# A change to a kernel

A Trainium2 kernel in raw Bass. Each change is traced through the code before it is run; then its result is given, and at the end why.

## The inputs

From the reference program:

~~~python
kernel_name = 'mk_metaformer_d4_conv_nchw512_r4_eb0edb'
~~~

The reference program's inputs, by name, type and shape:

~~~text
x: float32 [8, 128, 16, 16]
L0_conv_bias: float32 [128]
L0_conv_up_filter: float32 [12]
L0_conv_down_filter: float32 [12]
L0_ffn_Wg: float32 [128, 8]
L0_ffn_W1: float32 [8, 128, 512]
L0_ffn_b1: float32 [8, 512]
L0_ffn_W2: float32 [8, 512, 128]
L0_ffn_b2: float32 [8, 128]
L1_conv_qkv_w: float32 [384, 128, 1, 1]
L1_conv_agg_dw_w: float32 [384, 1, 5, 5]
L1_conv_agg_pw_w: float32 [384, 8, 1, 1]
L1_conv_proj_w: float32 [128, 256, 1, 1]
L1_conv_bn_gamma: float32 [128]
L1_conv_bn_beta: float32 [128]
L1_conv_bn_mean: float32 [128]
L1_conv_bn_var: float32 [128]
L1_ffn_Ins_tk: float32 [1, 16, 128]
L1_ffn_gate_w: float32 [128, 8]
L1_ffn_expert_w: float32 [8, 128, 128]
L1_ffn_expert_b: float32 [8, 128]
L1_ffn_gamma_w: float32 [8, 128]
L1_ffn_beta_w: float32 [8, 128, 128]
L1_ffn_rmod_w: float32 [128, 8]
L2_conv_w_in: float32 [256, 128]
L2_conv_b_in: float32 [256]
L2_conv_dw_w: float32 [224, 1, 7, 7]
L2_conv_dw_b: float32 [224]
L2_conv_pw0_w: float32 [64, 32]
L2_conv_pw0_b: float32 [64]
L2_conv_pw1_w: float32 [128, 64]
L2_conv_pw1_b: float32 [128]
L2_conv_w_out: float32 [128, 128]
L2_conv_b_out: float32 [128]
L2_ffn_pos_w: float32 [128, 1, 3]
L2_ffn_pos_b: float32 [128]
L2_ffn_qkv_w: float32 [384, 128]
L2_ffn_qkv_b: float32 [384]
L2_ffn_wo_w: float32 [128, 128]
L2_ffn_wo_b: float32 [128]
L3_conv_aux_matrix: float32 [64, 64]
L3_ffn_router: float32 [128, 8]
L3_ffn_shared_gate: float32 [128, 64]
L3_ffn_shared_up: float32 [128, 64]
L3_ffn_shared_down: float32 [64, 128]
L3_ffn_W_gate: float32 [8, 128, 64]
L3_ffn_W_up: float32 [8, 128, 64]
L3_ffn_W_down: float32 [8, 64, 128]
~~~

## The kernel

This version passes the check below. Parts that the changes do not touch are left out, as marked.

~~~python
import numpy as np
import concourse.bass as bass
from concourse import mybir
from contextlib import ExitStack
B, C, HW = 8, 128, 256
SIDE = 16
P = 128
SLOTS = 2
IMGS = 2
PASSES = B // (SLOTS * IMGS)
TILES = IMGS * HW // P
N = IMGS * HW
E = 8
# ... lines 14 to 19 left out
def _up_halves(m):
    lo, hi = max(0, -(-(ROWS_M * m - 11) // 2)), min(SIDE - 1, (ROWS_M * m + 2) // 2)
    return [h for h in (0, 1) if lo <= 8 * h + 7 and hi >= 8 * h]
UP_PARTS = [(m, h) for m in range(M_UP) for h in _up_halves(m)]
DOWN_PARTS = [(h, k) for h in (0, 1) for k in range(M_UP)
# ... lines 25 to 32 stand in the diff
N_UP = 3 * UP
N_DN = 8 * len(DOWN_PARTS) + SIDE
PACKS = {
    "first": [("ident", (P,)), ("tap_no", (N_UP + N_DN,)), ("taps", (2 * TAPS,)), ("conv_bias", (C,)),
# ... lines 37 to 56 left out
def metaformer(nc, a, stop=99):
# ... lines 58 to 61 left out
    AX = mybir.AxisListType
    ctx = ExitStack()
    with ctx:
        def sb(name, shape, dt=F32):
            return ctx.enter_context(nc.sbuf_tensor(name, shape, dt))
        def S(name):
            return ctx.enter_context(nc.semaphore(name))
        M = [ctx.enter_context(nc.psum_tensor(f"M{i}", [P, 512], F32)) for i in range(6)]
        TR = [ctx.enter_context(nc.psum_tensor(f"TR{i}", [P, 512], F32)) for i in range(2)]
        W = {}
# ... lines 72 to 83 left out
        ident, taps, conv_bias = W["ident"], W["taps"], W["conv_bias"]
        pick, Wg0, b1, W1, W2 = W["pick"], W["Wg0"], W["b1"], W["W1"], W["W2"]
        Wqkv1, dw1, pw1T, proj, headmask1 = W["Wqkv1"], W["dw1"], W["pw1T"], W["proj"], W["headmask1"]
        bn, ins, modw, exp_bT = W["bn"], W["ins"], W["modw"], W["exp_bT"]
        Wg1, Wexp = W["Wg1"], W["Wexp"]
# ... lines 89 to 105 left out
        w5 = sb("w5", [P, 3, L1_PE, P])
        w7 = sb("w7", [P, 2, L2_PE, P])
# ... lines 108 to 113 left out
        modb = sb("modb", [P, 16])
        btd = sb("btd", [P, E])
        bt = sb("bt", [E, C])
        X = [sb(f"X{s}", [P, TILES, C]) for s in range(SLOTS)]
        XT = [sb(f"XT{s}", [P, TILES, C]) for s in range(SLOTS)]
        XN = [sb(f"XN{s}", [P, N]) for s in range(SLOTS)]
# ... lines 120 to 123 left out
        lnrs = [sb(f"lnrs{s}", [P, TILES]) for s in range(SLOTS)]
        rt = [sb(f"rt{s}", [P, 8, TILES, E]) for s in range(SLOTS)]
# ... lines 126 to 132 stand in the diff
            o = at_[0]
            at_[0] += n
            assert at_[0] <= ARENA, at_[0]
# ... lines 136 to 140 left out
        picked = arena[:, 0:TAPS * (N_UP + N_DN)]
        beta_w = arena[:, 12288:12288 + E * C].rearrange("p (e c) -> p e c", e=E)
# ... lines 143 to 150 stand in the diff
        Q1 = [piece(512) for _ in range(SLOTS)]
        Q2 = [piece(512) for _ in range(SLOTS)]
        KVC = [[piece(512) for _ in range(2)] for _ in range(SLOTS)]
        KV = [[piece(TILES * 260, "p (t c) -> p t c", t=TILES) for _ in range(2)] for _ in range(SLOTS)]
        KM = [piece(2 * IMGS * 144, "p (g j c) -> p g j c", g=2, j=IMGS) for _ in range(SLOTS)]
# ... lines 156 to 159 left out
        at_[0] = 0
        P7 = [[piece(IMGS * L2_W * L2_W, "p (b y x) -> p b y x", b=IMGS, y=L2_W) for _ in range(2)]
              for _ in range(SLOTS)]
        A7 = [piece(512, "p (b y x) -> p b y x", b=IMGS, y=SIDE) for _ in range(2)]
# ... lines 164 to 170 left out
        at_[0] = 0
# ... lines 172 to 176 left out
        LG = [piece(512) for _ in range(3)]
# ... lines 178 to 189 left out
        at_[0] = 0
        HS = [piece(512) for _ in range(SLOTS)]
        HQ = [piece(512) for _ in range(SLOTS)]
        H1 = [piece(512) for _ in range(SLOTS)]
        H2 = [piece(512) for _ in range(SLOTS)]
        H3 = [piece(512) for _ in range(SLOTS)]
        hst = [sb(f"hst{s}", [P, 9, IMGS]) for s in range(SLOTS)]
        at_[0] = 0
# ... lines 198 to 235 left out
        logits_done = S("logits_done")
        router_shifted = S("router_shifted")
        router_exp = S("router_exp")
        comb_ready = S("comb_ready")
# ... lines 240 to 244 left out
        ffn_added = S("ffn_added")
        qkv_done = S("qkv_done")
        qkv_padded = S("qkv_padded")
# ... lines 248 to 256 left out
        dw5_acc = S("dw5_acc")
        dw5_done = S("dw5_done")
        dw5_out = S("dw5_out")
# ... lines 260 to 268 left out
        x_shifted = S("x_shifted")
        x_added = S("x_added")
        eo_done = S("eo_done")
        eo_added = S("eo_added")
        eb_done = S("eb_done")
        fused_done = S("fused_done")
        fused_padded = S("fused_padded")
        dw7_acc = S("dw7_acc")
        dw7_done = S("dw7_done")
        dw7_out = S("dw7_out")
# ... lines 279 to 307 left out
        had_copied = S("had_copied")
# ... lines 309 to 351 left out
        def _(pool):
            def link(ins):
                steps[0] += 1
                ins.then_inc(pool_step, 1)
                pool.wait_ge(pool_step, steps[0])
# ... lines 357 to 374 left out
            def ln_pow(p, n, slots=range(SLOTS)):
                for s in slots:
                    pool.wait_ge(ln_var, ln_index(n, s))
                    g.tensor_tensor(lnrs[s][:], lnve[s][:], mhalf[:], ALU.pow).then_inc(ln_rstd, 1)
# ... lines 379 to 384 left out
            with pool.Fori(0, PASSES) as p:
# ... lines 386 to 393 left out
                if stop >= 1:
# ... lines 395 to 401 left out
                    for i in range(2):
                        for t in range(L2_PE):
                            o = L2_TAPS - L2_PE + t
                            last = g.tensor_scalar(w7[:, i, t, :], ident[:], dw2[:, i, o:o + 1],
# ... lines 406 to 416 stand in the diff
                    ln_pow(p, 2, [1])
                    pool.wait_ge(later_in, 32)
                    pool.wait_ge(act_setup, 4)
                    for s in range(SLOTS):
# ... lines 421 to 423 left out
                        last.then_inc(x_shifted, 1)
# ... lines 425 to 452 left out
                if stop >= 5:
# ... lines 454 to 474 left out
                    for c in range(UNITS):
# ... lines 476 to 480 left out
                        g.tensor_tensor(PR[c % 2], E1[c % 2], E2[c % 2], ALU.subtract).then_inc(pr_ready, 1)
                        if c == 27 and stop >= 6:
                            ln_pow(p, 6, [0])
                    if stop >= 6:
                        ln_pow(p, 6, [1])
                if stop >= 6:
                    for s in range(SLOTS):
# ... lines 488 to 495 stand in the diff
        def _(act):
            A = nc.scalar.activation
# ... lines 498 to 504 left out
            A(modr[:], TR[0][0:16, 0:16], ACT.Copy).then_inc(act_setup, 1)
            act.wait_ge(pe_setup, 2)
            A(modb[:], TR[1][:, 0:16], ACT.Copy).then_inc(act_setup, 1)
            act.wait_ge(pe_setup, 5)
            A(bnrow[:].rearrange("p g c -> p (g c)"), M[0][:, 0:256], ACT.Copy).then_inc(act_setup, 1)
            A(bt[:], M[1][0:E, 0:C], ACT.Copy).then_inc(act_setup, 1)
            def ln_copy(p, n, s):
                act.wait_ge(xt_turned, ln_index(n, s) - 2)
                A(XN[s][:], TR[s][:], ACT.Copy).then_inc(xn_ready, 1)
            def router_act(p, r, s):
                act.wait_ge(router_shifted, 2 * r + s + 1)
                A(rt[s][:, 1], rt[s][:, 0], ACT.Exp).then_inc(router_exp, 1)
            def comb_copy(p, r, s):
                act.wait_ge(comb_turned, 2 * r + s + 1)
                A(combT[s][:], TR[s][0:E, :], ACT.Copy).then_inc(combT_ready, 1)
            with act.Fori(0, PASSES) as p:
                for s in range(SLOTS):
                    act.wait_ge(x_turned, s + 1)
                    A(X[s][:].rearrange("p t c -> p (t c)"), TR[s][:], ACT.Copy).then_inc(x_in, 1)
# ... lines 524 to 530 left out
                            .then_inc(up_gained, 1)
                if stop >= 1:
# ... lines 533 to 538 stand in the diff
                            c = 32 * s + i
                            e = c // 4
# ... lines 541 to 546 left out
                if stop >= 2:
# ... lines 548 to 551 left out
                    for s in range(SLOTS):
# ... lines 553 to 560 left out
                        for h in range(2):
                            act.wait_ge(kvpx_done, 2 * s + h + 1)
                            src = M[3 + h][:].rearrange("p (t c) -> p t c", t=2)
# ... lines 564 to 567 left out
                    def products5(k):
                        s, i = divmod(k, 3)
                        for t in range(L1_POOL):
                            dy, dx = divmod(L1_DVE + t, 5)
# ... lines 572 to 585 left out
                    for k in range(7):
                        if k < 6:
                            products5(k)
                        if k > 0:
                            act.wait_ge(dw5_done, k)
                            s, i = divmod(k - 1, 3)
                            dst = [Q2[s], KVC[s][0], KVC[s][1]][i]
                            A(dst, M[[5, 0, 1][i]][:], ACT.Copy if i == 2 else ACT.Relu).then_inc(dw5_out, 1)
# ... lines 594 to 601 left out
                            act.wait_ge(o_turned, 2 * s + g + 1)
                            A(OC[s][g], M[4 + g][:], ACT.Copy).then_inc(o_ready, 1)
# ... lines 604 to 609 stand in the diff
                if stop >= 4:
                    act.wait_ge(borders7, 1)
                    for s in range(SLOTS):
                        ln_copy(p, 4, s)
                    for s in range(SLOTS):
                        for i in range(2):
                            act.wait_ge(fused_done, 3 * s + i + 1)
                            n = P if i == 0 else 96
                            A(P7[s][i][0:n, :, L2_PAD:L2_PAD + SIDE, L2_PAD:L2_PAD + SIDE],
                              M[4 + i][0:n, :].rearrange("p (b y x) -> p b y x", b=IMGS, y=SIDE),
                              ACT.Identity, bias=bin_[0:n, i:i + 1]).then_inc(fused_padded, 1)
                        act.wait_ge(fused_done, 3 * s + 3)
                        A(PA[s][64:96, :], M[3][64:96, :], ACT.Identity, bias=bpa[64:96, :])\
                            .then_inc(fused_padded, 1)
                    def products7(k):
                        s, i = divmod(k, 2)
                        m = P if i == 1 else 96
                        for t in range(L2_POOL):
                            dy, dx = divmod(L2_DVE + t, 7)
# ... lines 629 to 707 left out
                if stop >= 6:
                    for s in range(SLOTS):
                        ln_copy(p, 6, s)
                    for s in range(SLOTS):
                        act.wait_ge(had_done, s + 1)
                        A(HS[s], M[2 + s][:], ACT.Copy).then_inc(had_copied, 1)
                        for j in range(IMGS):
                            last = A(HQ[s][:, 256 * j:256 * j + 256], M[2 + s][:, 256 * j:256 * j + 256],
                                     ACT.Square, accum_out=hst[s][:, 0, j:j + 1])
                        last.then_inc(had_sq, 1)
# ... lines 718 to 723 stand in the diff
                            c = 5 * s + i
                            n = P if i < 4 else 64
# ... lines 726 to 730 left out
                for s in range(SLOTS):
                    act.wait_ge(xf_turned, s + 1)
                    A(XC[s].rearrange("p b n -> p (b n)"), TR[s][:], ACT.Copy).then_inc(xf_ready, 1)
                next_pass(act, "act")
        @block.vector
        def _(dve):
            v = nc.vector
            steps = [0]
            def link(ins):
                steps[0] += 1
                ins.then_inc(dve_step, 1)
                dve.wait_ge(dve_step, steps[0])
            def mark(ins):
                steps[0] += 1
                ins.then_inc(dve_step, 1)
# ... lines 746 to 751 stand in the diff
                for t in range(TAPS):
                    k = mark(v.tensor_scalar(picked[:, (lo * TAPS + t * n):(lo * TAPS + t * n + n)],
                                             W["tap_no"][:, lo:lo + n], float(t),
                                             taps[:, f * TAPS + t:f * TAPS + t + 1], ALU.is_equal, ALU.mult))
                after(k)
                dst = filt[:, lo:lo + n]
# ... lines 758 to 765 left out
            v.tensor_scalar(bndiag[:, 1, :], ident[:], bncol[:, 0:1], None, ALU.mult).then_inc(dve_setup, 1)
# ... lines 767 to 777 left out
            def ln_stats(n, s):
                for t in range(TILES):
                    k = mark(v.bn_stats(lnst[s][:, t, :], X[s][:, t, :]))
                for t in range(TILES):
                    after(k - TILES + 1 + t)
                    k2 = mark(v.bn_aggr(lnmv[s][:, t, :], lnst[s][:, t, :]))
                after(k2)
                v.tensor_scalar(lnve[s][:], lnmv[s][:, :, 1], LN_EPS[n], None, ALU.add).then_inc(ln_var, 1)
            def ln_apply(n, s):
                dve.wait_ge(ln_rstd, ln_index(n, s))
                for t in range(TILES):
                    last = v.tensor_scalar(XT[s][:, t, :], X[s][:, t, :], lnmv[s][:, t, 0:1], lnrs[s][:, t:t + 1],
                                           ALU.subtract, ALU.mult)
                last.then_inc(xt_ready, 1)
# ... lines 792 to 831 stand in the diff
                dve.sem_clear(dve_step)
                steps[0] = 0
            new_steps()
# ... lines 835 to 841 stand in the diff
                        dve.wait_ge(up_done, c + 1)
# ... lines 843 to 851 left out
                for s in range(SLOTS):
                    dve.wait_ge(down_done, s + 1)
                    xv = X[s][:].rearrange("p (j h) c -> p h j c", h=2)
                    v.tensor_tensor(xv, xv, M[3 + s][:].rearrange("p (h j c) -> p h j c", h=2, j=IMGS),
# ... lines 856 to 866 stand in the diff
                            dve.wait_ge(ffn_down_done, c + 1)
                            if e > 0:
                                dve.wait_ge(ffn_added, c)
                            else:
                                dve.wait_ge(comb_ready, s + 1)
                            if e < E:
                                bank = M[[3, 5][(8 * s + e) % 2]]
# ... lines 874 to 880 left out
                            last.then_inc(ffn_added, 1)
                        if stop >= 2:
                            dve.wait_ge(ffn_added, 9 * s + 9)
                            layernorm(p, 2, s)
                if stop >= 2:
                    dve.wait_ge(later_in, 32)
                    dve.wait_ge(act_setup, 4)
                    for s in range(SLOTS):
                        for i in range(3):
# ... lines 890 to 893 left out
                            for t in range(L1_DVE):
                                dy, dx = divmod(t, 5)
# ... lines 896 to 919 left out
                    for s in range(SLOTS):
                        for i in range(4):
                            g, h = divmod(i, 2)
                            dve.wait_ge(num_done, 4 * s + i + 1)
                            src = M[i][:, 0:288].rearrange("p (t c) -> p t c", t=2)
# ... lines 925 to 931 left out
                    for s in range(SLOTS):
                        dve.wait_ge(proj_done, s + 1)
                        link(v.tensor_tensor(XT[s][:], TR[s][:].rearrange("p (t c) -> p t c", t=TILES),
                                             bnrow[:, 0, :].unsqueeze(1).to_broadcast([P, TILES, C]), ALU.mult))
                        dve.wait_ge(x_shifted, s + 1)
# ... lines 937 to 963 stand in the diff
                    for s in range(SLOTS):
                        for i in range(2):
                            n = P if i == 1 else 96
                            k = 2 * s + i + 1
                            dve.wait_ge(fused_padded, 3 * s + 2)
                            if k > 2:
                                dve.wait_ge(dw7_done, k - 2)
                            for t in range(L2_DVE):
                                dy, dx = divmod(t, 7)
# ... lines 973 to 986 left out
                    for s in range(SLOTS):
                        dve.wait_ge(dw7_out, 2 * s + 1)
                        dve.wait_ge(fused_padded, 3 * s + 3)
# ... lines 990 to 995 left out
                    for s in range(SLOTS):
                        dve.wait_ge(pw1_done, s + 1)
                        dve.wait_ge(dw7_out, 2 * s + 2)
                        v.scalar_tensor_tensor(G2[s], M[5][:], pwb1[:], D7[s][1], ALU.add, ALU.mult)\
                         .then_inc(g2_ready, 1)
                    for s in range(SLOTS):
                        dve.wait_ge(out2_done, s + 1)
                        link(v.tensor_tensor(X[s][:], X[s][:], TR[s][:].rearrange("p (t c) -> p t c", t=TILES), ALU.add))
                        v.tensor_tensor(X[s][:], X[s][:], bout[:].unsqueeze(1).to_broadcast([P, TILES, C]), ALU.add)\
# ... lines 1005 to 1012 stand in the diff
                            dve.wait_ge(qk_done, 3)
                        xn3 = XN[s][:].rearrange("p (b m) -> p b m", b=IMGS)
                        xq3 = XP.rearrange("p (b m) -> p b m", b=IMGS)
                        link(v.tensor_scalar(XP, XN[s][:], posw[:, 1:2], posw[:, 3:4], ALU.mult, ALU.add))
# ... lines 1017 to 1020 left out
                        v.tensor_tensor(XP, XP, XN[s][:], ALU.add).then_inc(xp_ready, 1)
                    def values(s):
                        dve.wait_ge(qk_done, 3 * s + 3)
                        dve.wait_ge(v_ones, 1)
                        v.tensor_tensor(Vh[s][:, :, :, 0:HD],
                                        M[2][:].rearrange("p (t h d) -> p t h d", t=TILES, h=HEADS),
                                        bv[:].rearrange("p (h d) -> p h d", h=HEADS).unsqueeze(1)
                                        .to_broadcast([P, TILES, HEADS, HD]), ALU.add).then_inc(v_ready, 1)
                    def divide(s, g):
                        dve.wait_ge(po_turned, 2 * s + g + 1)
                        src = M[2][:].rearrange("p (t h c) -> p t h c", t=TILES, h=4)
# ... lines 1032 to 1035 left out
                    def add_attention(s):
                        dve.wait_ge(wo_done, s + 1)
                        dve.wait_ge(x_shifted, 3 + s)
                        xf = X[s][:].rearrange("p t c -> p (t c)")
# ... lines 1040 to 1043 left out
                    for c in range(UNITS):
# ... lines 1045 to 1058 left out
                        lg = [LG[c % 3][:, q * 256:q * 256 + 256] for q in range(2)]
# ... lines 1060 to 1077 left out
                    divide(1, 1)
                    add_attention(1)
# ... lines 1080 to 1130 stand in the diff
                            n = P if i < 4 else 64
                            dve.wait_ge(silu_done, c + 1)
# ... lines 1133 to 1140 left out
                    for s in range(SLOTS):
                        dve.wait_ge(moe_done, s + 1)
                        xf = X[s][:].rearrange("p t c -> p (t c)")
                        v.tensor_tensor(xf, xf, M[s][:], ALU.add).then_inc(x_final, 1)
# ... lines 1145 to 1152 left out
        def _(pe):
            mm = nc.tensor.matmul
# ... lines 1155 to 1188 left out
            with pe.Fori(0, PASSES) as p:
# ... lines 1190 to 1254 left out
                if stop >= 2:
# ... lines 1256 to 1259 left out
                    for s in range(SLOTS):
                        pe.wait_ge(xn_ready, ln_index(2, s) - 2)
                        for i in range(3):
                            if s == 1:
                                pe.wait_ge(qkv_padded, i + 1)
                            mm(M[i][:], Wqkv1[:, i, :], XN[s][:], start=True, stop=True).then_inc(qkv_done, 1)
                        pe.wait_ge(ffn_added, 18)
                        for h in range(2):
                            if s == 1:
                                pe.wait_ge(kvpx_v, h + 1)
                            for t in range(2 * h, 2 * h + 2):
                                last = mm(M[3 + h][:, (t % 2) * 256:(t % 2) * 256 + 256],
# ... lines 1272 to 1294 stand in the diff
                            if g == 0:
                                pe.wait_ge(qkv_padded, 6)
# ... lines 1297 to 1300 left out
                    for s in range(SLOTS):
                        for g in range(2):
                            if g == 1:
                                pe.wait_ge(agg_px, 2 * s + 2)
                                pe.wait_ge(dw5_out, 6)
# ... lines 1306 to 1340 left out
                if stop >= 3:
                    for s in range(SLOTS):
                        ln_turn(p, 3, s)
# ... lines 1344 to 1363 stand in the diff
                    for s in range(SLOTS):
                        ln_turn(p, 4, s)
                    for s in range(SLOTS):
                        pe.wait_ge(xn_ready, ln_index(4, s) - 2)
                        for i in range(3):
                            if s == 1:
                                pe.wait_ge(fused_padded, i + 1)
# ... lines 1371 to 1393 stand in the diff
                            pe.wait_ge(fused_padded, 6)
                        else:
                            pe.wait_ge(g1_ready, 1)
                        mm(M[4][0:64, :], pwT0[64:96, :], G0[s][64:96, :], start=True, stop=True)\
                            .then_inc(pw0_done, 1)
                    for s in range(SLOTS):
# ... lines 1400 to 1402 left out
                        mm(M[5][:], pwT1[0:64, :], G1[s][0:64, :], start=True, stop=True).then_inc(pw1_done, 1)
# ... lines 1404 to 1409 left out
                if stop >= 5:
# ... lines 1411 to 1426 left out
                    def lg(c):
                        hh, j = divmod(c, 2)
                        s = hh // HEADS
                        pe.wait_ge(qm_ready, hh + 1)
                        pe.wait_ge(qk_ready, 2 * s + 2)
                        if c >= 2:
                            pe.wait_ge(lg_copied, c - 1)
                        for q in range(2):
                            t = 2 * j + q
                            last = mm(M[c % 2][:, q * 256:q * 256 + 256],
                                      QM[hh % 3][:, t * P:t * P + P], Kc[s][:, j * 256:j * 256 + 256],
                                      start=True, stop=True)
                        last.then_inc(lg_done, 1)
# ... lines 1440 to 1656 left out
~~~

## The check

Each version is built for the chip and then run in the instruction-level simulator with its race detector on. The run must end, and the outputs must be finite and agree with the reference within bounds. A version can fail by a data race, a semaphore race, a deadlock, NaN or inf, wrong values, a read of memory that it has not written, or a refusal by the build. The simulator fills memory that was never written with NaN and refuses most reads of bytes that still belong to an earlier tile.

## Change 1, to the kernel above

~~~diff
--- before.py
+++ after.py
@@ -25,8 +25,8 @@
               if ROWS_M * k + 2 >= 16 * h and ROWS_M * k <= 16 * h + 14 + 11]
 L1_TAPS, L1_PAD, L1_W = 25, 2, 20
 L2_TAPS, L2_PAD, L2_W = 49, 3, 22
-L1_DVE, L1_POOL = 9, 7
-L2_DVE, L2_POOL = 18, 14
+L1_DVE, L1_POOL = 10, 5
+L2_DVE, L2_POOL = 19, 12
 L1_PE, L2_PE = L1_TAPS - L1_DVE - L1_POOL, L2_TAPS - L2_DVE - L2_POOL
 RING = 3
 HEADS, HD = 8, 16
@@ -126,7 +126,7 @@
         rs1 = [sb(f"rs1{s}", [P, 8, TILES]) for s in range(SLOTS)]
         comb = [sb(f"comb{s}", [P, TILES, E]) for s in range(SLOTS)]
         combT = [sb(f"combT{s}", [E, N]) for s in range(SLOTS)]
-        ARENA = 70 * 256
+        ARENA = 70 * 256 + 128
         arena = sb("arena", [P, ARENA])
         at_ = [0]
         def piece(n, shape_str=None, **kw):
@@ -143,8 +143,10 @@
         at_[0] = 0
         H = [[piece(512) for _ in range(4)] for _ in range(2)]
         at_[0] = 0
+        at_[0] = ARENA - SLOTS * 3 * IMGS * L1_W * L1_W
         P5 = [[piece(IMGS * L1_W * L1_W, "p (b y x) -> p b y x", b=IMGS, y=L1_W) for _ in range(3)]
               for _ in range(SLOTS)]
+        at_[0] = 0
         A5 = [piece(512, "p (b y x) -> p b y x", b=IMGS, y=SIDE) for _ in range(2)]
         AP5 = [piece(512) for _ in range(2)]
         PROD5 = [piece(512) for _ in range(RING)]
@@ -406,11 +408,12 @@
                                                    None, ALU.mult)
                     last.then_inc(tap_mats, 1)
                 if stop >= 2:
-                    ln_pow(p, 2, [0])
-                    pool.wait_ge(ffn_added, 17)
                     for s in range(SLOTS):
                         for i in range(3):
                             g.memset(P5[s][i][:], 0.0)
+                    ln_pow(p, 2, [0])
+                    pool.wait_ge(ffn_added, 18)
+                    for s in range(SLOTS):
                         for gg in range(2):
                             last = g.memset(KV[s][gg][:, :, 256:257], 1.0)
                     last.then_inc(borders5, 1)
@@ -488,8 +491,8 @@
                         pool.wait_ge(ms_ready, s + 1)
                         g.tensor_tensor(hst[s][:, 2, :], hst[s][:, 1, :], phalf[:], ALU.pow)\
                          .then_inc(std_ready, 1)
-                        if stop >= 7:
-                            ln_pow(p, 7, [s])
+                if stop >= 7:
+                    ln_pow(p, 7)
                 new_steps()
                 next_pass(pool, "pool")
         @block.scalar
@@ -533,6 +536,7 @@
                     act.wait_ge(stage1_in, 32)
                     for s in range(SLOTS):
                         ln_copy(p, 1, s)
+                    for s in range(SLOTS):
                         router_act(p, 0, s)
                     for s in range(SLOTS):
                         for i in range(32):
@@ -604,6 +608,7 @@
                 if stop >= 3:
                     for s in range(SLOTS):
                         ln_copy(p, 3, s)
+                    for s in range(SLOTS):
                         router_act(p, 1, s)
                     for s in range(SLOTS):
                         comb_copy(p, 1, s)
@@ -718,6 +723,7 @@
                 if stop >= 7:
                     for s in range(SLOTS):
                         ln_copy(p, 7, s)
+                    for s in range(SLOTS):
                         router_act(p, 2, s)
                     for s in range(SLOTS):
                         for i in range(5):
@@ -746,6 +752,13 @@
                 return steps[0]
             def after(k):
                 dve.wait_ge(dve_step, k)
+            done = [0] * SLOTS
+            def begin(s, ins):
+                done[s] = mark(ins)
+            def in_turn(op):
+                for s in range(SLOTS):
+                    after(done[s])
+                    done[s] = mark(op(s))
             dve.wait_ge(first_in, 16)
             v.tensor_reduce(inssum[:], ins[:], AX.X, ALU.add).then_inc(dve_setup, 1)
             def filters(lo, n, f):
@@ -792,40 +805,47 @@
             def layernorm(p, n, s):
                 ln_stats(n, s)
                 ln_apply(n, s)
-            def router(p, r, s, gamma=None, renorm=False):
-                R = [rt[s][:, i] for i in range(8)]
-                q = [rs1[s][:, i] for i in range(8)]
+            def router(r, gamma=None, renorm=False):
+                R = lambda s, i: rt[s][:, i]
+                q = lambda s, i: rs1[s][:, i]
                 wide = lambda t: t.unsqueeze(2).to_broadcast([P, TILES, E])
                 pk = pick[:].unsqueeze(1).to_broadcast([P, TILES, E])
-                dve.wait_ge(logits_done, 2 * r + s + 1)
-                lg = TR[s][:, 0:TILES * E].rearrange("p (t e) -> p t e", t=TILES)
-                if gamma is None:
-                    link(v.tensor_copy(R[2], lg))
-                else:
-                    link(v.tensor_tensor(R[2], lg, gamma.unsqueeze(1).to_broadcast([P, TILES, E]), ALU.add))
-                link(v.tensor_reduce(q[0], R[2], AX.X, ALU.max))
-                v.tensor_tensor(R[0], R[2], wide(q[0]), ALU.subtract).then_inc(router_shifted, 1)
-                dve.wait_ge(router_exp, 2 * r + s + 1)
-                link(v.tensor_reduce(q[1], R[1], AX.X, ALU.add))
-                link(v.reciprocal(q[2], q[1]))
-                link(v.tensor_tensor(R[3], R[1], wide(q[2]), ALU.mult))
-                src = R[3]
+                lg = lambda s: TR[s][:, 0:TILES * E].rearrange("p (t e) -> p t e", t=TILES)
+                for s in range(SLOTS):
+                    dve.wait_ge(logits_done, 2 * r + s + 1)
+                    if gamma is None:
+                        first = v.tensor_copy(R(s, 2), lg(s))
+                    else:
+                        first = v.tensor_tensor(R(s, 2), lg(s), gamma.unsqueeze(1).to_broadcast([P, TILES, E]),
+                                                ALU.add)
+                    begin(s, first)
+                in_turn(lambda s: v.tensor_reduce(q(s, 0), R(s, 2), AX.X, ALU.max))
+                for s in range(SLOTS):
+                    after(done[s])
+                    v.tensor_tensor(R(s, 0), R(s, 2), wide(q(s, 0)), ALU.subtract).then_inc(router_shifted, 1)
+                for s in range(SLOTS):
+                    dve.wait_ge(router_exp, 2 * r + s + 1)
+                    begin(s, v.tensor_reduce(q(s, 1), R(s, 1), AX.X, ALU.add))
+                in_turn(lambda s: v.reciprocal(q(s, 2), q(s, 1)))
+                in_turn(lambda s: v.tensor_tensor(R(s, 3), R(s, 1), wide(q(s, 2)), ALU.mult))
                 for i in range(2):
-                    link(v.tensor_reduce(q[3 + i], src, AX.X, ALU.max))
-                    link(v.tensor_tensor(R[4], src, wide(q[3 + i]), ALU.is_equal))
-                    link(v.tensor_tensor(R[4], R[4], pk, ALU.mult))
-                    link(v.tensor_reduce(q[5], R[4], AX.X, ALU.max))
-                    link(v.tensor_tensor(R[5 + i], R[4], wide(q[5]), ALU.is_equal))
+                    src = 3 if i == 0 else 7
+                    in_turn(lambda s: v.tensor_reduce(q(s, 3 + i), R(s, src), AX.X, ALU.max))
+                    in_turn(lambda s: v.tensor_tensor(R(s, 4), R(s, src), wide(q(s, 3 + i)), ALU.is_equal))
+                    in_turn(lambda s: v.tensor_tensor(R(s, 4), R(s, 4), pk, ALU.mult))
+                    in_turn(lambda s: v.tensor_reduce(q(s, 5), R(s, 4), AX.X, ALU.max))
+                    in_turn(lambda s: v.tensor_tensor(R(s, 5 + i), R(s, 4), wide(q(s, 5)), ALU.is_equal))
                     if i == 0:
-                        link(v.scalar_tensor_tensor(R[7], R[5], -2.0, R[3], ALU.mult, ALU.add))
-                        src = R[7]
-                link(v.tensor_tensor(R[5], R[5], R[6], ALU.add))
+                        in_turn(lambda s: v.scalar_tensor_tensor(R(s, 7), R(s, 5), -2.0, R(s, 3), ALU.mult, ALU.add))
+                in_turn(lambda s: v.tensor_tensor(R(s, 5), R(s, 5), R(s, 6), ALU.add))
                 if renorm:
-                    link(v.tensor_tensor(q[6], q[3], q[4], ALU.add))
-                    link(v.tensor_scalar(q[6], q[6], 1e-6, None, ALU.add))
-                    link(v.reciprocal(q[7], q[6]))
-                    link(v.tensor_tensor(R[3], R[3], wide(q[7]), ALU.mult))
-                v.tensor_tensor(comb[s][:], R[3], R[5], ALU.mult).then_inc(comb_ready, 1)
+                    in_turn(lambda s: v.tensor_tensor(q(s, 6), q(s, 3), q(s, 4), ALU.add))
+                    in_turn(lambda s: v.tensor_scalar(q(s, 6), q(s, 6), 1e-6, None, ALU.add))
+                    in_turn(lambda s: v.reciprocal(q(s, 7), q(s, 6)))
+                    in_turn(lambda s: v.tensor_tensor(R(s, 3), R(s, 3), wide(q(s, 7)), ALU.mult))
+                for s in range(SLOTS):
+                    after(done[s])
+                    v.tensor_tensor(comb[s][:], R(s, 3), R(s, 5), ALU.mult).then_inc(comb_ready, 1)
             def new_steps():
                 if steps[0]:
                     after(steps[0])
@@ -835,7 +855,9 @@
             with dve.Fori(0, PASSES) as p:
                 for s in range(SLOTS):
                     dve.wait_ge(x_in, s + 1)
-                    layernorm(p, 0, s)
+                    ln_stats(0, s)
+                for s in range(SLOTS):
+                    ln_apply(0, s)
                 for s in range(SLOTS):
                     for m in range(7):
                         c = 7 * s + m
@@ -856,11 +878,12 @@
                                     ALU.add).then_inc(x_after_conv, 1)
                     dve.wait_ge(x_after_conv, s + 1)
                     if stop >= 1:
-                        layernorm(p, 1, s)
+                        ln_stats(1, s)
                 if stop >= 1:
+                    for s in range(SLOTS):
+                        ln_apply(1, s)
                     dve.wait_ge(stage1_in, 32)
-                    for s in range(SLOTS):
-                        router(p, 0, s, renorm=True)
+                    router(0, renorm=True)
                     for s in range(SLOTS):
                         for e in range(E + 1):
                             c = 9 * s + e
@@ -937,27 +960,36 @@
                         v.tensor_tensor(X[s][:], X[s][:], XT[s][:], ALU.add).then_inc(x_added, 1)
                         dve.wait_ge(x_added, s + 1)
                         if stop >= 3:
-                            layernorm(p, 3, s)
+                            ln_stats(3, s)
                 if stop >= 3:
                     for s in range(SLOTS):
-                        router(p, 1, s, gamma=modb[:, 0:8])
+                        ln_apply(3, s)
+                    router(1, gamma=modb[:, 0:8])
+                    for s in range(SLOTS):
                         dve.wait_ge(comb_ready, 3 + s)
                         link(v.tensor_tensor(rt[s][:, 0], comb[s][:],
                                              modb[:, 8:16].unsqueeze(1).to_broadcast([P, TILES, E]), ALU.mult))
                     for s in range(SLOTS):
-                        for t in range(TILES):
+                        for t2 in range(0, TILES, 2):
+                            last2 = [0, 0]
                             for h in range(2):
-                                c = 8 * s + 2 * t + h
-                                dve.wait_ge(eo_done, c + 1)
+                                c = 8 * s + 2 * t2 + 2 * h
+                                dve.wait_ge(eo_done, c + 2)
                                 for e in range(4):
-                                    link(v.scalar_tensor_tensor(X[s][:, t, :], M[c % 3][:, e * C:e * C + C],
-                                                                rt[s][:, 0, t, 4 * h + e:4 * h + e + 1],
-                                                                X[s][:, t, :], ALU.mult, ALU.add))
-                                v.nop().then_inc(eo_added, 1)
+                                    for d in range(2):
+                                        t = t2 + d
+                                        if last2[d]:
+                                            after(last2[d])
+                                        last2[d] = mark(v.scalar_tensor_tensor(
+                                            X[s][:, t, :], M[(c + d) % 4][:, e * C:e * C + C],
+                                            rt[s][:, 0, t, 4 * h + e:4 * h + e + 1],
+                                            X[s][:, t, :], ALU.mult, ALU.add))
+                                for d in range(2):
+                                    after(last2[d])
+                                v.nop().then_inc(eo_added, 2)
                         dve.wait_ge(eb_done, s + 1)
                         xf = X[s][:].rearrange("p t c -> p (t c)")
-                        link(v.tensor_tensor(xf, xf, M[3][:], ALU.add))
-                        v.nop().then_inc(x_shifted, 0) if False else None
+                        link(v.tensor_tensor(xf, xf, M[4][:], ALU.add))
                         if stop >= 4:
                             layernorm(p, 4, s)
                 if stop >= 4:
@@ -1005,8 +1037,10 @@
                          .then_inc(x_after_l2, 1)
                         dve.wait_ge(x_after_l2, s + 1)
                         if stop >= 5:
-                            layernorm(p, 5, s)
+                            ln_stats(5, s)
                 if stop >= 5:
+                    for s in range(SLOTS):
+                        ln_apply(5, s)
                     def positions(s):
                         dve.wait_ge(xn_ready, ln_index(5, s) - 2)
                         if s == 1:
@@ -1080,51 +1114,54 @@
                     if stop >= 6:
                         layernorm(p, 6, 1)
                 if stop >= 6:
-                    for s in range(SLOTS):
-                        q = [hst[s][:, i, :] for i in range(9)]
+                    MAGIC = 1.5 * 2.0 ** 23
+                    q = lambda s, i: hst[s][:, i, :]
+                    half = lambda t, j: t[:, HW * j:HW * j + HW]
+                    def by_image(dst, src, s1, s2, o1, o2=None):
+                        for s in range(SLOTS):
+                            after(done[s])
+                            for j in range(IMGS):
+                                done[s] = mark(v.tensor_scalar(half(dst[s], j), half(src[s], j),
+                                                               hst[s][:, s1, j:j + 1],
+                                                               None if s2 is None else hst[s][:, s2, j:j + 1],
+                                                               *((o1,) if o2 is None else (o1, o2))))
+                    for s in range(SLOTS):
                         dve.wait_ge(ss_done, s + 1)
-                        v.tensor_scalar(q[1], M[4][:, 2 * s:2 * s + 2], 1.0 / (C * HW), None, ALU.mult)\
+                        v.tensor_scalar(q(s, 1), M[4][:, 2 * s:2 * s + 2], 1.0 / (C * HW), None, ALU.mult)\
                          .then_inc(ms_ready, 1)
+                    for s in range(SLOTS):
                         dve.wait_ge(std_ready, s + 1)
-                        link(v.tensor_scalar(q[3], q[2], 2.513930578568423, 1e-8, ALU.mult, ALU.add))
-                        link(v.tensor_scalar(q[4], q[3], 2.0 / 15.0, None, ALU.mult))
-                        link(v.reciprocal(q[5], q[4]))
-                        link(v.tensor_scalar(q[6], q[4], 0.5, None, ALU.mult))
-                        link(v.tensor_scalar(q[7], q[3], -1.0, None, ALU.mult))
-                        link(v.tensor_scalar(q[8], q[2], 2.513930578568423 / 15.0, None, ALU.mult))
-                        MAGIC = 1.5 * 2.0 ** 23
-                        dve.wait_ge(had_copied, s + 1)
-                        def both(dst, src, s1, s2, o1, o2):
-                            for j in range(IMGS):
-                                c_ = lambda i: q[i][:, j:j + 1] if isinstance(i, int) else i
-                                k = mark(v.tensor_scalar(dst[:, 256 * j:256 * j + 256], src[:, 256 * j:256 * j + 256],
-                                                         c_(s1), c_(s2), o1, o2))
-                            after(k)
-                        both(H1[s], HS[s], 3, 7, ALU.min, ALU.max)
-                        for j in range(IMGS):
-                            k = mark(v.tensor_scalar(H1[s][:, 256 * j:256 * j + 256], H1[s][:, 256 * j:256 * j + 256],
-                                                     q[5][:, j:j + 1], None, ALU.mult))
-                        after(k)
-                        link(v.tensor_scalar(H1[s], H1[s], 0.5, MAGIC, ALU.add, ALU.add))
-                        link(v.tensor_scalar(H1[s], H1[s], -MAGIC, None, ALU.add))
-                        both(H1[s], H1[s], 4, 6, ALU.mult, ALU.subtract)
-                        link(v.tensor_tensor(H2[s], H1[s], HS[s], ALU.subtract))
-                        link(v.scalar_tensor_tensor(H2[s], H2[s], -1.0, H2[s], ALU.mult, ALU.max))
-                        for j in range(IMGS):
-                            k = mark(v.tensor_scalar(H2[s][:, 256 * j:256 * j + 256], H2[s][:, 256 * j:256 * j + 256],
-                                                     q[8][:, j:j + 1], None, ALU.is_le))
-                        after(k)
-                        link(v.tensor_tensor(H2[s], HS[s], H2[s], ALU.mult))
-                        link(v.tensor_tensor(H3[s], H1[s], H2[s], ALU.subtract))
-                        link(v.tensor_tensor(H3[s], H2[s], H3[s], ALU.add))
+                        begin(s, v.tensor_scalar(q(s, 3), q(s, 2), 2.513930578568423, 1e-8, ALU.mult, ALU.add))
+                    in_turn(lambda s: v.tensor_scalar(q(s, 4), q(s, 3), 2.0 / 15.0, None, ALU.mult))
+                    in_turn(lambda s: v.reciprocal(q(s, 5), q(s, 4)))
+                    in_turn(lambda s: v.tensor_scalar(q(s, 6), q(s, 4), 0.5, None, ALU.mult))
+                    in_turn(lambda s: v.tensor_scalar(q(s, 7), q(s, 3), -1.0, None, ALU.mult))
+                    in_turn(lambda s: v.tensor_scalar(q(s, 8), q(s, 2), 2.513930578568423 / 15.0, None, ALU.mult))
+                    dve.wait_ge(had_copied, 2)
+                    by_image(H1, HS, 3, 7, ALU.min, ALU.max)
+                    by_image(H1, H1, 5, None, ALU.mult)
+                    in_turn(lambda s: v.tensor_scalar(H1[s], H1[s], 0.5, MAGIC, ALU.add, ALU.add))
+                    in_turn(lambda s: v.tensor_scalar(H1[s], H1[s], -MAGIC, None, ALU.add))
+                    by_image(H1, H1, 4, 6, ALU.mult, ALU.subtract)
+                    in_turn(lambda s: v.tensor_tensor(H2[s], H1[s], HS[s], ALU.subtract))
+                    in_turn(lambda s: v.scalar_tensor_tensor(H2[s], H2[s], -1.0, H2[s], ALU.mult, ALU.max))
+                    by_image(H2, H2, 8, None, ALU.is_le)
+                    in_turn(lambda s: v.tensor_tensor(H2[s], HS[s], H2[s], ALU.mult))
+                    in_turn(lambda s: v.tensor_tensor(H3[s], H1[s], H2[s], ALU.subtract))
+                    in_turn(lambda s: v.tensor_tensor(H3[s], H2[s], H3[s], ALU.add))
+                    for s in range(SLOTS):
+                        after(done[s])
                         xf = X[s][:].rearrange("p t c -> p (t c)")
                         v.tensor_tensor(xf, xf, H3[s], ALU.add).then_inc(x_after_had, 1)
+                    for s in range(SLOTS):
                         dve.wait_ge(x_after_had, s + 1)
                         if stop >= 7:
-                            layernorm(p, 7, s)
+                            ln_stats(7, s)
+                    for s in range(SLOTS):
+                        if stop >= 7:
+                            ln_apply(7, s)
                 if stop >= 7:
-                    for s in range(SLOTS):
-                        router(p, 2, s)
+                    router(2)
                     for s in range(SLOTS):
                         for i in range(5):
                             c = 5 * s + i
@@ -1272,23 +1309,26 @@
                                           XN[s][:, t * P:t * P + P], Wqkv1[:, 1:3, :].rearrange("p i c -> p (i c)"),
                                           start=True, stop=True)
                             last.then_inc(kvpx_done, 1)
-                    for s in range(SLOTS):
-                        for i in range(3):
-                            k = 3 * s + i + 1
-                            bank = M[[5, 0, 1][i]]
-                            pe.wait_ge(qkv_padded, k if s == 1 else max(k, 3 + i))
-                            if i > 0 and s == 0:
-                                pe.wait_ge(qkv_padded, 3 + i)
-                            if s == 1:
-                                pe.wait_ge(dw5_out, i + 1)
-                            for t in range(L1_TAPS - L1_PE, L1_TAPS):
-                                dy, dx = divmod(t, 5)
-                                mm(bank[:].rearrange("p (b y x) -> p b y x", b=IMGS, y=SIDE),
-                                   w5[:, i, t - L1_TAPS + L1_PE, :], P5[s][i][:, :, dy:dy + SIDE, dx:dx + SIDE],
-                                   start=t == L1_TAPS - L1_PE, stop=False)
-                            pe.wait_ge(dw5_acc, k)
-                            mm(bank[:], pw1T[:, i, :], A5[k % 2].rearrange("p b y x -> p (b y x)"),
-                               start=False, stop=True).then_inc(dw5_done, 1)
+                    def taps5(k):
+                        s, i = divmod(k, 3)
+                        pe.wait_ge(qkv_padded, max(k + 1, min(6, 4 + i)))
+                        if s == 1:
+                            pe.wait_ge(dw5_out, i + 1)
+                        for t in range(L1_TAPS - L1_PE, L1_TAPS):
+                            dy, dx = divmod(t, 5)
+                            mm(M[[5, 0, 1][i]][:].rearrange("p (b y x) -> p b y x", b=IMGS, y=SIDE),
+                               w5[:, i, t - L1_TAPS + L1_PE, :], P5[s][i][:, :, dy:dy + SIDE, dx:dx + SIDE],
+                               start=t == L1_TAPS - L1_PE, stop=False)
+                    def close5(k):
+                        i = k % 3
+                        pe.wait_ge(dw5_acc, k + 1)
+                        mm(M[[5, 0, 1][i]][:], pw1T[:, i, :], A5[(k + 1) % 2].rearrange("p b y x -> p (b y x)"),
+                           start=False, stop=True).then_inc(dw5_done, 1)
+                    taps5(0)
+                    for k in range(6):
+                        if k + 1 < 6:
+                            taps5(k + 1)
+                        close5(k)
                     for s in range(SLOTS):
                         for g in range(2):
                             pe.wait_ge(dw5_out, 3 * s + g + 2)
@@ -1344,20 +1384,21 @@
                     for s in range(SLOTS):
                         logits(p, 1, 3, s, Wg1)
                     for s in range(SLOTS):
-                        for t in range(TILES):
+                        for t2 in range(0, TILES, 2):
                             for h in range(2):
-                                c = 8 * s + 2 * t + h
-                                if c >= 3:
-                                    pe.wait_ge(eo_added, c - 2)
-                                mm(M[c % 3][:], XN[s][:, t * P:t * P + P],
-                                   Wexp[:, 4 * h:4 * h + 4, :].rearrange("p e c -> p (e c)"),
-                                   start=True, stop=True).then_inc(eo_done, 1)
+                                for d in range(2):
+                                    c = 8 * s + 2 * t2 + 2 * h + d
+                                    if c >= 4:
+                                        pe.wait_ge(eo_added, c - c % 2 - 2)
+                                    mm(M[c % 4][:], XN[s][:, (t2 + d) * P:(t2 + d) * P + P],
+                                       Wexp[:, 4 * h:4 * h + 4, :].rearrange("p e c -> p (e c)"),
+                                       start=True, stop=True).then_inc(eo_done, 1)
                         comb_turn(p, 1, s)
                         pe.wait_ge(combT_ready, 3 + s)
                         if s == 1 and stop >= 4:
                             pe.wait_ge(xt_ready, ln_index(4, 0))
                         for t in range(TILES):
-                            last = mm(M[3][:, t * C:t * C + C], combT[s][:, t * P:t * P + P], bt[:],
+                            last = mm(M[4][:, t * C:t * C + C], combT[s][:, t * P:t * P + P], bt[:],
                                       start=True, stop=True)
                         last.then_inc(eb_done, 1)
                 if stop >= 4:
@@ -1371,23 +1412,33 @@
                             out = [M[4][:], M[5][0:96, :], M[3][64:96, :]][i]
                             mm(out, [Win[:, 0:128], Win[:, 128:224], Win[:, 224:256]][i], XN[s][:],
                                start=True, stop=True).then_inc(fused_done, 1)
-                    for s in range(SLOTS):
-                        for i in range(2):
-                            n = P if i == 1 else 96
-                            k = 2 * s + i + 1
-                            pe.wait_ge(fused_padded, 3 * s + 2)
-                            if s == 1:
-                                pe.wait_ge(dw7_out, i + 1)
-                            bank = M[i][0:n, :]
-                            for t in range(L2_TAPS - L2_PE, L2_TAPS):
-                                dy, dx = divmod(t, 7)
-                                mm(bank.rearrange("p (b y x) -> p b y x", b=IMGS, y=SIDE),
-                                   w7[0:n, 1 - i, t - L2_TAPS + L2_PE, 0:n],
-                                   P7[s][1 - i][0:n, :, dy:dy + SIDE, dx:dx + SIDE],
-                                   start=t == L2_TAPS - L2_PE, stop=False)
-                            pe.wait_ge(dw7_acc, k)
-                            mm(bank, ident[0:n, 0:n], A7[k % 2][0:n].rearrange("p b y x -> p (b y x)"),
-                               start=False, stop=True).then_inc(dw7_done, 1)
+                    def taps7(k):
+                        s, i = divmod(k, 2)
+                        n = P if i == 1 else 96
+                        pe.wait_ge(fused_padded, 3 * s + 2)
+                        if s == 1:
+                            pe.wait_ge(dw7_out, i + 1)
+                        for t in range(L2_TAPS - L2_PE, L2_TAPS):
+                            dy, dx = divmod(t, 7)
+                            mm(M[i][0:n, :].rearrange("p (b y x) -> p b y x", b=IMGS, y=SIDE),
+                               w7[0:n, 1 - i, t - L2_TAPS + L2_PE, 0:n],
+                               P7[s][1 - i][0:n, :, dy:dy + SIDE, dx:dx + SIDE],
+                               start=t == L2_TAPS - L2_PE, stop=False)
+                    def close7(k):
+                        n = P if k % 2 == 1 else 96
+                        pe.wait_ge(dw7_acc, k + 1)
+                        mm(M[k % 2][0:n, :], ident[0:n, 0:n], A7[(k + 1) % 2][0:n].rearrange("p b y x -> p (b y x)"),
+                           start=False, stop=True).then_inc(dw7_done, 1)
+                    taps7(0)
+                    for k in range(4):
+                        if k == 3:
+                            close7(k)
+                        elif k == 1:
+                            taps7(2)
+                            close7(1)
+                        else:
+                            taps7(k + 1)
+                            close7(k)
                     for s in range(SLOTS):
                         pe.wait_ge(g0_ready, s + 1)
                         if s == 0:
~~~

### Trace

1. The hunks in order.
   - Tap split: L1 goes 9/7 to 10/5 and L2 18/14 to 19/12, so `L1_PE` goes 9 to 10 and `L2_PE` 17 to 18. `w5` and `w7` grow.
   - `ARENA` gains 128 floats.
   - `P5` moves to the arena's end, and `A5` onward start at 0.
   - Pool: the `P5` memset moves ahead of `ffn_added`, and the wait becomes 18. `ln_pow(p, 7)` moves after both std steps.
   - ACT: three loops are split into `ln_copy` for both slots, then `router_act`.
   - DVE: `begin`/`in_turn` are added, and `router` handles both slots.
   - DVE: `ln_stats` and `ln_apply` are separated for n = 0, 1, 3, 5, 7.
   - Expert sums use `M[0..3]` in pairs, and the bias uses `M[4]`.
   - Hadamard slots are interleaved.
   - PE: `taps5/close5`, expert banks `c % 4`, bias `M[4]`, `taps7/close7`.

2. Space. `w5` grows 3·1·128·4 = 1536 bytes, `w7` 2·1·128·4 = 1024, the arena 512: 3072 bytes per partition. The total cannot be formed from the printed lines, so a refusal stays possible but unsupported.

3. Arena layout of stage 2. `P5` takes 2·3·2·400 = 4800 floats and starts at 18048 − 4800 = 13248. From 0: `A5` 1024, `AP5` to 2048, `PROD5` to 3584, `Q1` to 4608, `Q2` to 5632, `KVC` to 7680, `KV` (4·1040) to 11840, `KM` (2·576) to 12992. In the old layout the same chain ended at 17792 of 17920, so at most 128 floats of further chained pieces existed. Now 256 are free before `P5`. The chained pieces do not meet `P5`. Lines 156-159 are left out; if one resets `at_[0]` to 0 to reuse dead `P5` bytes, it now lands on `A5`, `AP5`, `PROD5` and perhaps `Q1`. That cannot be settled here.

4. Does the early memset of `P5` hit live data? `H` is 8·512 = 4096 floats from 0, disjoint from 13248. `beta_w` is 12288..13312, which overlaps by 64 floats. `A(bt[:], M[1]...)` stands in ACT's setup, ahead of its loop, so the beta work belongs to setup. Pool reaches the memset only after its earlier `ln_pow` calls, whose `ln_var` increments come from DVE's loop, after DVE's setup. Stage 7 buffers of the previous pass are guarded by `next_pass`, whose body is left out.

5. Pool order in stage 2. Memset `P5`, `ln_pow(p, 2, [0])`, wait `ffn_added` 18, memset `KV`, `borders5`. DVE reaches `ffn_added` 18 only after `layernorm(p, 2, 0)`, which needs Pool's rstd for slot 0. That is issued before the wait, so there is no cycle. `last.then_inc(borders5, 1)` covers the `P5` memsets too, because each Q7 core is strict FIFO and serves the same partitions.

6. Is a deadlock possible with the two-slot router? DVE needs `logits_done` 2r+1 and 2r+2 before the first `router_shifted`. Slot 1's logits need slot 1's XN, which ACT copies. ACT now runs `ln_copy` for s = 0, 1, then `router_act`. All three sites (r = 0, 1, 2) are split so. The printed PE stage 3 turns both, then does both logits, and `comb_turn` comes later. Stages 1 and 7 on PE are left out.

7. Router data. Each slot writes `R(s,2)` by `begin`. Every `in_turn` waits `after(done[s])`, and `done[s]` is that slot's last mark. `dve_step` rises in queue order, so a count k means instruction k is complete. The lambdas run inside the loop trip, so `i` and `src` are current: src is 3, then 7, and `R(s,7)` is written at i = 0. For renorm, `q3` and `q4` both survive. Stale `done` after `new_steps` is overwritten by `begin` before use.

8. Layer-norm splits. Stats order is slot 0, slot 1, so `ln_var` counts keep their indices, and the `xt_ready` order is unchanged too. Buffers `lnst`, `lnmv`, `lnve`, `lnrs` are per slot. For n = 0, DVE now needs `x_in` 2 before any apply. ACT copies both slots ahead of its up-conv work, and that copy needs only the transposes. For n = 3 the product in `XT[s]` is consumed, with `x_added` waited, before `ln_apply(3, s)` overwrites it. For n = 7, `ms_ready` 1, 2 lead to std 1, 2, and `ln_pow(p, 7)` follows both; DVE's stats need no Pool step after std 2.

9. Expert sums. PE: c = 0,1 are tokens 0,1 with half 0 in banks 0,1; c = 2,3 are half 1 in banks 2,3. c = 4 waits `eo_added` 4−0−2 = 2, c = 5 also 2, c = 8 waits 6, c = 15 waits 15−1−2 = 12. DVE: c = 0 waits `eo_done` 2 and reads `M[0]`, `M[1]`, then increments by 2. The last group c = 14 waits 16 and reads banks 2 and 3. Bank c−4 is free in each case: for c = 15 count 12 covers c = 11. The nop is a sequencer instruction and no completion signal, but `after(last2[d])` for both d precedes it. Accumulating chains on `X[s][:, t, :]` wait per d. The step of 2 is on a nop; the Trainium skill's overview states compute semaphores step by 1, yet the increment is a plain sequencer update and all waits are even.

10. Bank 3 and bank 4. `M[3]` at c = 3 was last read by DVE on `num_done`, which precedes projection, LN 3 and the XN it feeds. `M[4]` was last read by ACT into `OC`, likewise earlier. At s = 1 the bias matmul rewrites `M[4]` after `xt_ready` for LN 4 slot 0, which follows DVE's linked read. The fused matmul into `M[4]` needs XN of LN 4, whose slot 1 transpose (issued before it) follows the second read.

11. `taps5`. Waits are k=0: 4; k=1: 5; k=2: 6; k=3: max(4,4)=4; k=4: 5; k=5: 6. `M[0]` was read at count 4 and `M[1]` at 5, both covered. Sequence: taps0, taps1, close0, taps2, close1, taps3 (wait `dw5_out` 1, fed by close0), close2, taps4 (2, close1), close3, taps5 (3, close2), close4, close5. ACT's output 1 needs products of k = 1 first, which depend on earlier qkv counts, not on later taps. Open groups lie in different banks: 5, 0, 1. The skill's PSUM page makes zero regions per bank, so none clears another. `A5[(k+1) % 2]` equals the old one-based index.

12. `taps7`. Order: t0, t1, c0, t2 (`dw7_out` 1), c1, t3 (`dw7_out` 2), c2, c3. Banks 0 and 1 alternate. DVE's third accumulation waits `dw7_done` 1, given by c0. No cycle appears.

13. Pool tap counts 5 and 12 with `RING` 3: the ring's index lines are left out, but the old counts 7 and 14 were not multiples of 3 either, so a per-k restart would have had to be handled already. The `w5` and `w7` offsets use the constants.

14. Hadamard. `begin` on q3, then q4 to q8 in turn. `by_image` marks two halves, and the next step waits the last mark. `H1`, `H2`, `H3` and `hst` are per slot. `had_copied` 2 depends on ACT and PE alone. `x_after_had` is waited before stats. The arithmetic matches the old lines.

15. Weighing. No printed line gives a fault. The riskiest new access is Pool's early write of 13248..18048, closed against `H` by the offset `ARENA - SLOTS * 3 * IMGS * L1_W * L1_W` and against setup by the earlier `ln_var` waits. Remaining doubt lies in lines 156-159, which could overlay the moved buffers and give a race, and in the SBUF total. A pass is the likelier forecast.

Verdict before the run: it passes the check (chance of passing: 72 in 100).

### Result

The version passed the check.

## Why change 1 passed

A near version deadlocked:

~~~text
DeadlockException: Deadlock detected!
simulate(): machine quiescent with 70 timeline(s) still parked — deadlock:
  core 0 I-1875: parked on SemWait { wait: SyncWait { sync_type: semaphore, id: 140, ant_name: Some("logits_done"), wait_mode: sem_ge_imm, wait_value: Some(2), wait_reg: None }, receive_overhead_ns: 7 }
  core 0 I-247: parked on SemWait { wait: SyncWait { sync_type: semaphore, id: 128, ant_name: Some("ln_var"), wait_mode: sem_ge_imm, wait_value: Some(5), wait_reg: None }, receive_overhead_ns: 35 }
[cut]
~~~

From that version to this one:

~~~diff
--- before.py
+++ after.py
@@ -537,4 +537,5 @@
                     for s in range(SLOTS):
                         ln_copy(p, 1, s)
+                    for s in range(SLOTS):
                         router_act(p, 0, s)
                     for s in range(SLOTS):
@@ -608,4 +609,5 @@
                     for s in range(SLOTS):
                         ln_copy(p, 3, s)
+                    for s in range(SLOTS):
                         router_act(p, 1, s)
                     for s in range(SLOTS):
@@ -722,4 +724,5 @@
                     for s in range(SLOTS):
                         ln_copy(p, 7, s)
+                    for s in range(SLOTS):
                         router_act(p, 2, s)
                     for s in range(SLOTS):
~~~

The merged `router` made this easy to break. DVE now takes `dve.wait_ge(logits_done, 2 * r + s + 1)` for both slots before it issues the first `.then_inc(router_shifted, 1)`. Slot 1's logits need `XN[1]`, which ACT writes in `ln_copy(p, n, 1)`. That copy must therefore precede ACT's first `act.wait_ge(router_shifted, 2 * r + s + 1)`. The added `for s in range(SLOTS):` before each `router_act` secures this for r = 0, 1 and 2.

In the near version ACT ran `ln_copy` and `router_act` for slot 0 first. The message shows `logits_done` parked at 2, which is r = 0, s = 1. ACT would be parked on `router_shifted` 1, behind which slot 1's copy never issues; that entry is cut, so this is likely. The `ln_var` wait at 5 is likely Pool's `ln_pow(p, 2, [0])`, a follower of the stall. The second and third sites have the same cycle, but the near run stopped at the first, so they are not run.

The old kernel could keep the single loop because its router incremented `router_shifted` for slot 0 before waiting for slot 1's logits. The rule, that a queue stopped at a wait cannot issue the later instruction which the wait depends on, comes from the code's order and the message.

On a chip. No chip run of this version is shown, and a pass in the simulator leaves that open.

The trace in hindsight. The forecast was right. Step 6 decided it: it saw the two-slot wait and checked all three ACT sites.

Two slips change nothing. Step 13, "were not multiples of 3 either": the new count 12 is 4·3; only 5 is not. Step 14, `had_copied` 2 "depends on ACT and PE alone": ACT's `ln_copy(p, 6, s)` precedes it, and that chain needs DVE's `layernorm(p, 6, 1)` and Pool's `ln_pow(p, 6, [1])`, both issued earlier.

Steps 3, 4, 6 and 13 rest partly on left-out lines: the arena pieces, `next_pass`, PE's stages 1 and 7, and the ring index. The pass settles for the simulator the doubts over SBUF space and the overlay.

To carry over. When a per-slot routine is merged so that one engine waits for both slots before its first signal, check on every partner queue that slot 1's producer stands ahead of the wait for slot 0's signal, at each call site.
